# A change to a kernel

A Trainium2 kernel in raw Bass. Each change is traced through the code before it is run; then its result is given, and at the end why.

## The kernel

This version passes the check below. Parts that the changes do not touch are left out, as marked.

~~~python
import numpy as np
from contextlib import ExitStack, contextmanager
import concourse.bass as bass
from concourse import mybir
F32 = mybir.dt.float32
I32 = mybir.dt.int32
BF16 = mybir.dt.bfloat16
ALU = mybir.AluOpType
ACT = mybir.ActivationFunctionType
AX = mybir.AxisListType.X
P = 128
NB = 128
S = 64
D = 64
TILES = NB * S // P
IT = 16
# ... lines 17 to 22 left out
        self.ctx = ctx
        self.bank = [ctx.enter_context(nc.psum_tensor(f"bank{i}", [P, 512], F32)) for i in range(8)]
# ... lines 25 to 29 left out
        self.ident, self.ones, self.upto, self.before, self.iota = c["ident"], c["ones"], c["upto"], c["before"], c["iota"]
        self.falling, self.heads, self.halves, self.own_tile, self.own_half = c["falling"], c["heads"], c["halves"], c["own_tile"], c["own_half"]
        self.of_image, self.same_image, self.pick_row = c["of_image"], c["same_image"], c["pick_row"]
        self.minus_image, self.eight = c["minus_image"], c["eight"]
    def sb(self, name, shape, dt=F32, ctx=None):
        n = self.built[name] = self.built.get(name, 0) + 1
        return (ctx or self.ctx).enter_context(self.nc.sbuf_tensor(name if n == 1 else f"{name}_{n}", list(shape), dt))
# ... lines 37 to 106 left out
    sp = np.zeros((4, KQ, KYG, KX, 2, GI))
# ... lines 108 to 161 left out
def fno_prelude(t, d, f):
# ... lines 163 to 166 left out
    with ExitStack() as ctx:
        sb = lambda name, shape: t.sb("fp_" + name, shape, ctx=ctx)
# ... lines 169 to 176 left out
        with t.stage("even_in", "odd_in", "small_in", "fold_done", "fold_turned", "s_done", "s_moved", "b_sum", "qb_done", "own", "even_kept", "odd_kept", "proj_kept", "proj_ready") as \
                (block, even_in, odd_in, small_in, fold_done, fold_turned, s_done, s_moved, b_sum, qb_done, own, even_kept, odd_kept, proj_kept, proj_ready):
            raw_in, kept = (even_in, odd_in), (even_kept, odd_kept)
# ... lines 180 to 248 left out
        sb = lambda name, shape: t.sb("f_" + name, shape, ctx=ctx)
# ... lines 250 to 260 left out
def fno(t, d, ranks):
# ... lines 262 to 268 left out
    with ExitStack() as ctx:
# ... lines 270 to 272 left out
        sb = lambda name, shape, dt=F32: t.sb("f_" + name, shape, dt, ctx=ctx)
# ... lines 274 to 296 left out
        with t.stage(*names) as (block, g_loaded, x0_done, x0_moved, x1_done, x1_moved, lift_done, lift_moved, q0_done, q0_moved,
# ... lines 298 to 379 left out
            def _(p):
                for k in range(SEND_STEPS):
                    p.wait_ge(placed, k // PART_STEPS + 1)
                    p.wait_ge(rows_in[k // PART_STEPS % 2], 16 * (k // PART_STEPS // 2 + 1))
                    p.wait_ge(y_done, send_at(k) + 1)
                    ranks.send(p, k, 0, STEP_COLS // 2, sent[k % HD_SENDS])
                    p.wait_ge(y_done, send_at(k) + 4)
                    ranks.send(p, k, STEP_COLS // 2, STEP_COLS, sent[k % HD_SENDS])
                for j in range(HD_SENDS):
                    p.wait_ge(sent[j], 16 * STEP_COLS * SEND_STEPS // HD_SENDS)
                p.sem_inc(scattered, 1)
            @block.tensor
            def _(pe):
# ... lines 393 to 422 left out
                def mix(u, half):
                    gi, l = u // LAYERS, u % LAYERS
                    for k4 in range(KX // 4):
# ... lines 426 to 434 left out
                        for j in range(4):
                            kx = k4 * 4 + j
                            for r in range(2):
                                for kg in range(KYG):
                                    for q in range(2):
# ... lines 440 to 443 left out
                                        lo = (1 - r) * CH
# ... lines 445 to 550 left out
            def _(act):
# ... lines 552 to 612 left out
                def in_modes(u, ch):
                    for b in range(4):
# ... lines 615 to 617 left out
                        act.activation(dst, t.bank[6 + b % 2][:, 0:288].rearrange("p (k m b) -> p k m b", k=KYG, b=2), ACT.Copy).then_inc(e_moved, 1)
                def head(gi):
                    act.wait_ge(q_added, CHUNKS * LAYERS * (gi + 1))
                    for hf in range(2):
                        act.activation(qa[:, hf, :], qa[:, hf, :], ACT.Relu, bias=f.qb[:, 0:1]).then_inc(relu_done, 1)
                    for n in range(2):
                        act.wait_ge(o_done, 2 * gi + n + 1)
                        act.activation(hq[:, n * 8:(n + 1) * 8, :], t.bank[n][:, :].rearrange("p (k d) -> p k d", d=D), ACT.Identity, bias=const["q2_b_rep"][:, 0:1]).then_inc(o_moved, 1)
# ... lines 626 to 646 left out
            def _(v):
                c = Chain(v, own)
                def rank_part(n):
# ... lines 650 to 659 left out
                    lo, hi = rank_items(n)
# ... lines 661 to 720 left out
        def _(act):
            if centre:
                act.wait_ge(centred, 1)
            act.activation(tmp, base, ACT.Square).then_inc(squared, 1)
            act.wait_ge(var_ready, 1)
            act.activation(var, var, ACT.Sqrt).then_inc(std_ready, 1)
def turn_stage(t, src, dst):
    nc = t.nc
    with t.stage("turned", "moved") as (block, turned, moved):
        G = src.shape[1] // GT
        @block.tensor
        def _(pe):
            for g in range(G):
                if g >= 2:
                    pe.wait_ge(moved, g - 1)
                for k in range(GT):
                    last = pe.transpose(t.bank[g % 2][0:D, k * P:(k + 1) * P], src[:, g * GT + k, :], t.ident[:, :])
                last.then_inc(turned, 1)
        @block.scalar
        def _(act):
            for g in range(G):
                act.wait_ge(turned, g + 1)
                act.activation(dst[0:D, g * 512:(g + 1) * 512], t.bank[g % 2][0:D, :], ACT.Copy).then_inc(moved, 1)
def l0_attention(t, q_w):
    nc = t.nc
    with ExitStack() as ctx:
# ... lines 747 to 752 left out
            def _(v):
                v.memset(att[:], 0.0)
        with nc.Fori(0, STEPS) as it:
# ... lines 756 to 758 left out
            with t.stage("q_done", "q_moved", "s_done", "a_ready", "v_done", "h_added") as (block, q_done, q_moved, s_done, a_ready, v_done, h_added):
                @block.tensor
                def _(pe):
                    def values(g):
                        pe.wait_ge(a_ready, g + 1)
                        if g >= 2:
                            pe.wait_ge(h_added, g - 1)
# ... lines 766 to 768 left out
                    for g in range(G):
                        if g >= 2:
                            pe.wait_ge(q_moved, g - 1)
                        pe.matmul(t.bank[g % 2][0:D, :], q_w, xt[0:D, g * 512:(g + 1) * 512], start=True, stop=True).then_inc(q_done, 1)
# ... lines 773 to 783 left out
                def _(act):
                    for g in range(G):
                        if g >= 2:
                            act.wait_ge(v_done, g - 1)
                        act.wait_ge(s_done, g + 1)
                        for hf in range(2):
                            r = slice(hf * S, hf * S + S)
                            sc = t.bank[2 + g % 2][r, :].rearrange("p (k c) -> p k c", c=P)[:, :, r]
                            last = act.activation(att[r, g % 2, :, r], sc, ACT.Sigmoid)
                        last.then_inc(a_ready, 1)
                @block.vector
                def _(v):
                    def add(g):
                        v.wait_ge(v_done, g + 1)
                        hg = t.h[:, bass.ds(it * IT + g * GT, GT), :]
                        v.tensor_tensor(hg, hg, t.bank[4 + g % 2][:, 0:GT * D].rearrange("p (k d) -> p k d", d=D), ALU.add).then_inc(h_added, 1)
                    for g in range(G):
                        v.wait_ge(q_done, g + 1)
# ... lines 802 to 857 left out
class TopTwoGate:
    def __init__(self, t, ctx, gw):
        self.t, self.gw = t, gw
        self.b = GateBuffers(t, ctx, "e1", TILES, 8)
# ... lines 862 to 888 left out
class ImageGate:
# ... lines 890 to 907 left out
    def vector(self, v, c, bank, l_done, gates):
# ... lines 909 to 916 left out
        load, over = b.p1[:, 0, :], b.p2[:, 0, :]
        c.link(v.tensor_scalar(load, t.bank[3][:, 0:8], float(S), None, ALU.mult))
        c.link(v.tensor_scalar(over, load, self.cap, None, ALU.is_gt))
# ... lines 920 to 922 left out
        c.link(v.tensor_tensor(load, load, over, ALU.mult))
# ... lines 924 to 977 left out
def experts(t, name, make_gate, E, F, act_fn, w1, b1, w2, b2, pick, base, finish, gain=None, shift=None, beside=None):
# ... lines 979 to 984 left out
    with ExitStack() as ctx:
        sb = lambda n, shape: t.sb(f"{name}_{n}", shape, ctx=ctx)
# ... lines 987 to 999 left out
        h_bank, g_bank, y_bank, o_bank, l_bank = t.bank[0:4], t.bank[4:6], t.bank[6], t.bank[7], t.bank[2]
        gate_sems = [n for n in ("shifted", "exped", "picked", "counted", "mean_ready", "logit_done", "shares", "load_done", "apart", "spread_ready", "g_done")]
# ... lines 1002 to 1020 stand in the diff
            def _(pe):
                def turn_in(j):
# ... lines 1023 to 1064 left out
                def seconds(p):
                    g, v = p // pairs, p % pairs
                    if v == 0:
                        if g >= 1:
                            pe.wait_ge(y_moved, g)
                        pe.matmul(y_bank[0:D, :], b2[0:E, :], gate_t[0:E, g % 2, :], start=True, stop=False, skip_group_check=True)
                    pe.wait_ge(gated, 2 * p + 2)
                    for j in range(2):
                        n = 2 * p + j
                        half = slice(j * D, j * D + D)
                        pe.matmul(y_bank[half, :], w2[:, 2 * v + j, :], hid[:, n % HR, :], start=(j == 1 and v == 0), stop=(v == pairs - 1), skip_group_check=True).then_inc(y_done, 1)
# ... lines 1076 to 1112 left out
            def _(act):
# ... lines 1114 to 1122 left out
                for i in range(CK):
                    squares(i)
                    root(i)
                    for j in range(4 * i, 4 * i + 4):
                        act.wait_ge(xt_turned, j + 1)
                        act.activation(xt[:, j * 512:(j + 1) * 512], t.bank[j % 2][:, :], ACT.Copy).then_inc(xt_moved, 1)
                gate.scalar(act)
                def turned_gates(g):
# ... lines 1131 to 1133 left out
                    act.activation(gate_t[:, g % 2, :], o_bank[:, :], ACT.Copy).then_inc(gt_moved, 1)
                def move_out(g):
# ... lines 1136 to 1138 left out
                    act.activation(yt[:, g % 2, :], y_bank[:, :], ACT.Copy).then_inc(y_moved, 1)
                turned_gates(0)
                for n in range(GS * units):
# ... lines 1142 to 1151 left out
                    act.activation(hid[:, n % HR, :], h_bank[n % 4][:, :], act_fn, bias=b1[:, s:s + 1]).then_inc(u_moved, 1)
# ... lines 1153 to 1161 left out
            def _(v):
                c = Chain(v, own)
                def norm_in(i):
                    hi = t.h[:, i * IT:(i + 1) * IT, :]
                    c.link(v.tensor_reduce(mean[:], hi, AX, ALU.add))
# ... lines 1167 to 1171 left out
                    v.tensor_tensor(x[:, :, 0, :], hi, bc(mean[:], D), ALU.add).then_inc(centred, 1)
# ... lines 1173 to 1199 left out
                def add_out(i):
                    hi = t.h[:, i * IT:(i + 1) * IT, :]
                    c.link(v.tensor_tensor(hi, hi, acc[:, i * IT:(i + 1) * IT, :], ALU.add))
                def guard_out(i):
                    hi = t.h[:, i * IT:(i + 1) * IT, :]
                    ai, lo, to = acc[:, i * IT:(i + 1) * IT, :], x[:, :, 0, :], sq[:]
                    big = 3.4028234663852886e38
                    c.link(v.tensor_scalar(to, ai, 0.0, 1e4, ALU.is_gt, ALU.mult))
                    c.link(v.tensor_scalar(lo, ai, 0.0, -1e4, ALU.is_lt, ALU.mult))
# ... lines 1209 to 1222 left out
                def norm_out_c(i):
                    hi, ai = t.h[:, i * IT:(i + 1) * IT, :], acc[:, i * IT:(i + 1) * IT, :]
# ... lines 1225 to 1258 left out
def dense_stage(t, src_t, w, dst, width, base=None, K=D + 1):
    per = 512 // width if width > D else GT
    IT = dst.shape[1]
    with t.stage("m_done", "m_moved") as (block, m_done, m_moved):
        @block.tensor
        def _(pe):
            for g in range(IT // per):
                if g >= 2:
                    pe.wait_ge(m_moved, g - 1)
                for k in range(per):
                    n = g * per + k
                    last = pe.matmul(t.bank[g % 2][:, k * width:(k + 1) * width], src_t[0:K, n * P:(n + 1) * P], w, start=True, stop=True)
                last.then_inc(m_done, 1)
        @block.vector
        def _(v):
            for g in range(IT // per):
                v.wait_ge(m_done, g + 1)
                b = t.bank[g % 2][:, 0:per * width].rearrange("p (k d) -> p k d", d=width)
                if base is None:
                    v.tensor_copy(dst[:, g * per:(g + 1) * per, :], b).then_inc(m_moved, 1)
                else:
                    v.tensor_tensor(dst[:, g * per:(g + 1) * per, :], b, base[:, g * per:(g + 1) * per, :], ALU.add).then_inc(m_moved, 1)
# ... lines 1281 to 1328 left out
            def _(act):
                for n in range(2 * G):
                    act.wait_ge(low_done, n + 1)
                    if n >= 2:
                        act.wait_ge(e_used, n - 1)
                    act.activation(sbuf(n, ex), sbuf(n, low), ACT.Exp).then_inc(ex_done, 1)
# ... lines 1335 to 1385 left out
        def _(pe):
            for g in range(G):
                if g >= 2:
                    pe.wait_ge(m_moved, g - 1)
                pe.matmul(t.bank[g % 2][0:D, :], w, xt[0:D + 1, g * 512:(g + 1) * 512], start=True, stop=True).then_inc(m_done, 1)
        @block.scalar
        def _(act):
            for g in range(G):
                act.wait_ge(m_done, g + 1)
                act.activation(dst[0:D, g * 512:(g + 1) * 512], t.bank[g % 2][0:D, :], func).then_inc(m_moved, 1)
# ... lines 1396 to 1404 left out
        def _(v):
            v.memset(xt[D:D + 1, :], 1.0)
            v.memset(qt[D:D + 1, :], 1.0)
            v.memset(va[:, :, D:D + 1], 1.0)
    return x, y, z, xt, qt, va
def l2_attention(t, wq, wkv, g1, b1, w1, w2, g2, b2):
    nc = t.nc
    with ExitStack() as ctx:
        x, y, z, xt, qt, va = attention_buffers(t, ctx, "a2")
        with nc.Fori(0, STEPS) as it:
# ... lines 1415 to 1421 left out
            act_dense_stage(t, xt, w1, qt, ACT.Gelu)
# ... lines 1423 to 1428 left out
        def _(v):
            v.tensor_tensor(out, a, b, ALU.add)
def l3_attention(t, n1, wq, wkv, wo, n2):
    nc = t.nc
    with ExitStack() as ctx:
        x, y, z, xt, qt, va = attention_buffers(t, ctx, "a3")
        with nc.Fori(0, STEPS) as it:
# ... lines 1436 to 1439 left out
            linear_attention(t, xt, wq, wkv, qt, y, va, z)
            turn_stage(t, z, xt)
# ... lines 1442 to 1452 stand in the diff
        sb = lambda name, shape: t.sb("a1_" + name, shape, ctx=ctx)
        x = sb("x", [P, GP, 2, D])
# ... lines 1455 to 1460 left out
        wsum = sb("wsum", [D + 1, NH])
        ks = sb("k", [P, 2, NH, S])
# ... lines 1463 to 1468 stand in the diff
        at = sb("at", [P, 2, 4, P])
        ot = sb("ot", [P, 2, GP, S])
        sg = sb("sg", [P, GP, S])
        y = sb("y", [P, GP, S])
        sums, den_b, turn_b, q_b, any_b, out_b = t.bank[0:2], t.bank[2], t.bank[3], t.bank[4:6], t.bank[6], t.bank[7]
# ... lines 1474 to 1480 stand in the diff
            def _(v):
                v.memset(xt[D:D + 1, :, :, :], 1.0)
# ... lines 1483 to 1493 stand in the diff
            @block.vector
            def _(v):
# ... lines 1496 to 1516 left out
                def gated(g):
                    v.wait_ge(sg_done, g + 1)
                    if g >= 1:
                        v.wait_ge(fan_done, g)
                    v.tensor_tensor(y[:], ot[:, g % 2], sg[:], ALU.mult).then_inc(y_ready, 1)
                def add(g):
                    v.wait_ge(fan_done, g + 1)
                    hg = t.h[:, g * GP:(g + 1) * GP, :]
                    v.tensor_tensor(hg, hg, any_b[:, :].rearrange("p (k d) -> p k d", d=D), ALU.add).then_inc(h_added, 1)
                c.link(v.tensor_reduce(wsum[:], wq.rearrange("p (h w) -> p h w", w=D), AX, ALU.add))
                v.tensor_scalar(wsum[:], wsum[:], -1.0, None, ALU.mult).then_inc(wsum_ready, 1)
                centre(0)
                variance(0)
                scaled(0)
# ... lines 1531 to 1540 stand in the diff
                        g, r = k // GP, k % GP
                        if g + 1 < GROUPS and r == 3 and i == 2:
                            centre(g + 1)
                        if g + 1 < GROUPS and r == 3 and i == 7:
                            variance(g + 1)
                        if g + 1 < GROUPS and r == 3 and i == 13:
# ... lines 1547 to 1553 stand in the diff
            @block.scalar
            def _(act):
                def turned_in(g, j):
                    act.wait_ge(xt_turned, 2 * g + j + 1)
                    if g >= 2:
                        act.wait_ge(out_done, GP * (g - 1))
                    b = any_b[:, :].rearrange("p (k m q i) -> p k m q i", k=4, m=2, q=Q4)
                    now = slice(4 * j, 4 * j + 4)
                    act.activation(xt[0:D, g % 2, now, :], any_b[0:D, :].rearrange("p (k s) -> p k s", k=4), ACT.Copy)
                    for m in range(2):
                        act.activation(xq[0:D, g % 2, now].rearrange("p k (q m i) -> p m k q i", q=Q4, m=2)[:, m], b[0:D, :, m], ACT.Copy)
                    for m in range(2):
                        r = slice(m * D, (m + 1) * D)
                        last = act.activation(xk[r, g % 2, now, :], any_b[r, :].rearrange("p (k m s) -> p m k s", k=4, m=2)[:, m], ACT.Copy)
                    last.then_inc(xt_moved, 1)
                def keys(k):
                    act.wait_ge(xt_moved, k // 4 + 1)
                    if k >= 2:
                        act.wait_ge(sum_done, I16 * (k - 1))
# ... lines 1573 to 1578 stand in the diff
                def root(g):
                    act.wait_ge(var_ready, g + 1)
                    act.activation(var[:], var[:], ACT.Sqrt).then_inc(std_ready, 1)
                def exp1(k):
                    act.wait_ge(sum_done, I16 * (k + 1))
                    act.activation(ex[:], sums[k % 2][:, :], ACT.Exp, scale=-0.125).then_inc(ex_done, 1)
                def log(k):
                    act.wait_ge(den_done, k + 1)
                    act.activation(ln[:], den_b[:, :], ACT.Ln, bias=1.0).then_inc(ln_done, 1)
                def exp2(k):
                    act.wait_ge(add_done, k + 1)
                    if k >= 2:
                        act.wait_ge(out_done, k - 1)
                    act.activation(a[:, k % 2].rearrange("p h s -> p (h s)"), sums[k % 2][:, :], ACT.Exp, scale=-0.125).then_inc(a_done, 1)
                def values(k):
                    act.wait_ge(vf_done, k + 1)
                    if k >= 2:
                        act.wait_ge(out_done, k - 1)
                    for m in range(2):
                        last = act.activation(vf[:, k % 2, :, m, :], any_b[:, :].rearrange("p (h w) -> p h w", w=D), ACT.Copy, scale=t.of_image[:, m:m + 1])
                    last.then_inc(vf_moved, 1)
                def backs(k):
                    act.wait_ge(vb_done, k + 1)
                    act.activation(vb[:, k % 2].rearrange("p m c w -> p (m c w)"), any_b[:, :], ACT.Copy).then_inc(vb_moved, 1)
                def move(k):
                    act.wait_ge(turn_done, k + 1)
                    if k >= 2:
                        act.wait_ge(out_done, k - 1)
                    for m in range(2):
                        last = act.activation(at[:, k % 2, :, m * S:(m + 1) * S].rearrange("p c (q i) -> p c q i", q=Q4),
                                              turn_b[:, :].rearrange("p (c q m i) -> p m c q i", q=Q4, m=2, i=I16)[:, m], ACT.Copy)
                    last.then_inc(at_moved, 1)
                def outs(k):
                    act.wait_ge(out_done, k + 1)
                    if k >= 2 * GP and k % GP == 0:
                        act.wait_ge(y_ready, k // GP - 1)
                    act.activation(ot[:, k // GP % 2, k % GP, :], out_b[:, k % 2 * S:k % 2 * S + S], ACT.Copy).then_inc(o_moved, 1)
                def gate(g):
                    act.wait_ge(o_moved, GP * (g + 1))
                    if g >= 1:
                        act.wait_ge(y_ready, g)
                    act.activation(sg[:], ot[:, g % 2], ACT.Sigmoid, scale=1.702).then_inc(sg_done, 1)
                squares(0)
                root(0)
# ... lines 1623 to 1651 stand in the diff
            @block.tensor
            def _(pe):
                free = [None]
                def take_any(then):
                    if free[0] is not None:
# ... lines 1657 to 1661 left out
                    for n in range(4):
                        last = pe.transpose(any_b[:, n * P:(n + 1) * P], x[:, 4 * j + n].rearrange("p a d -> p (a d)"), t.ident[:, :])
                    last.then_inc(xt_turned, 1)
# ... lines 1665 to 1671 stand in the diff
                    last.then_inc(q_done, 1)
                def offsets(k):
                    pe.wait_ge(ks_done, k + 1)
                    if k >= 2:
                        pe.wait_ge(a_done, k - 1)
# ... lines 1677 to 1686 stand in the diff
                    if k >= 1:
                        pe.wait_ge(ln_done, k)
                    pe.matmul(den_b[:, :], t.same_image[:, :], ex[:], start=True, stop=True).then_inc(den_done, 1)
                def add_log(k):
                    pe.wait_ge(ln_done, k + 1)
                    pe.matmul(sums[k % 2][:, :], t.eight[:, :], ln[:], start=False, stop=True, skip_group_check=True).then_inc(add_done, 1)
                def values(k):
                    pe.wait_ge(xt_moved, k // 4 + 1)
                    take_any((vf_moved, k + 1))
                    pe.matmul(any_b[:, :], xq[:, k // GP % 2, k % GP, :], wvf, start=True, stop=True).then_inc(vf_done, 1)
                def backs(k):
                    take_any((vb_moved, k + 1))
# ... lines 1699 to 1701 left out
                    last.then_inc(vb_done, 1)
                def turn(k):
                    pe.wait_ge(a_done, k + 1)
                    if k >= 1:
                        pe.wait_ge(at_moved, k)
                    for n in range(4):
                        last = pe.transpose(turn_b[:, n * P:(n + 1) * P], a[:, k % 2, 2 * n:2 * n + 2, :].rearrange("p e s -> p (e s)"), t.ident[:, :])
                    last.then_inc(turn_done, 1)
                def out(k):
                    pe.wait_ge(at_moved, k + 1)
                    pe.wait_ge(vf_moved, k + 1)
                    pe.wait_ge(vb_moved, k + 1)
                    if k >= 2:
                        pe.wait_ge(o_moved, k - 1)
                    dst = out_b[:, k % 2 * S:k % 2 * S + S]
                    for e in range(NH):
                        pe.matmul(dst, vf[:, k % 2, e].rearrange("p m w -> p (m w)"), a[:, k % 2, e, :], start=(e == 0), stop=False, skip_group_check=True)
                    for n in range(4):
                        for m in range(2):
                            last = pe.matmul(dst[m * D:(m + 1) * D, :], vb[:, k % 2, m, n, :], at[:, k % 2, n, m * S:(m + 1) * S], start=False, stop=(n == 3), skip_group_check=True)
                    last.then_inc(out_done, 1)
                def fan_in(g):
                    pe.wait_ge(y_ready, g + 1)
                    take_any((h_added, g + 1))
# ... lines 1726 to 1729 left out
                    last.then_inc(fan_done, 1)
# ... lines 1731 to 1734 left out
                for k in range(TILES + 1):
                    g, r = k // GP, k % GP
                    for i in range(I16):
# ... lines 1738 to 1763 left out
LISTED = EDGES + NODES
COLS = LISTED // P
RUN = 64
CHUNKS_E = LISTED // (P * RUN)
ROWS = LISTED // RUN
HD, EX = 4, 4
# ... lines 1770 to 1774 left out
class Scatter:
# ... lines 1776 to 1779 left out
    def fetch(self, sp, step, loaded):
        sp.dma_start(self.idx[:], self.place[:, bass.ds(step * self.n, self.n)]).then_inc(loaded, 16)
        sp.dma_start(self.rows[:], self.edges[:, bass.ds(step * self.n, self.n), :]).then_inc(loaded, 16)
    def fetch_all(self, sp, loaded):
        sp.dma_start(self.idx[:], self.place).then_inc(loaded, 16)
        sp.dma_start(self.rows[:], self.edges).then_inc(loaded, 16)
        sp.wait_ge(loaded, 32)
    def send_some(self, p, first, count, sent):
        for k in range(first, first + count):
            p.indirect_dma_start(out=self.dst, out_offset=bass.IndirectOffsetOnAxis(ap=self.idx[:, k:k + 1], axis=0),
                                 in_=self.rows[:, k, :], in_offset=None).then_inc(sent, 16)
    def send(self, p, sent):
        for k in range(self.n):
            p.indirect_dma_start(out=self.dst, out_offset=bass.IndirectOffsetOnAxis(ap=self.idx[:, k:k + 1], axis=0),
                                 in_=self.rows[:, k, :], in_offset=None).then_inc(sent, 16)
        p.wait_ge(sent, 16 * self.n)
PARTS = 4
QC = COLS // PARTS
# ... lines 1798 to 1807 left out
def rank_items(n):
# ... lines 1809 to 1817 left out
    lo = start + sum(per[m % 4] for m in range(origin, n))
    return min(lo, end), min(lo + per[n % 4], end)
class EdgeRank:
    def __init__(self, t, ctx, d):
        sb = lambda name, shape, dt=F32: t.sb("r_" + name, shape, dt, ctx=ctx)
# ... lines 1823 to 1828 left out
        self.key = sb("key", [P, COLS], BF16)
# ... lines 1830 to 1856 left out
    def send(self, p, k, lo, hi, sent):
        for j in range(lo, hi):
            at = k % PART_STEPS * STEP_COLS + j
            p.indirect_dma_start(out=self.dst, out_offset=bass.IndirectOffsetOnAxis(ap=self.pos[:, k // PART_STEPS, at:at + 1], axis=0),
                                 in_=self.rows[:, k // PART_STEPS % 2, at, :], in_offset=None).then_inc(sent, 16)
def clamp_edges(t, d, rank):
    with ExitStack() as ctx:
        sb = lambda name, shape, dt=F32: t.sb("s_" + name, shape, dt, ctx=ctx)
        edges = sb("edges", [P, COLS, 2], I32)
        node, source, mask = [sb(k, [P, COLS]) for k in ("node", "source", "mask")]
        low = sb("low", [P, COLS], I32)
        minus = sb("minus", [1, 2], I32)
        with t.stage("f_loaded", "own", "clamped", "sent") as (block, loaded, own, clamped, sent):
            @block.sync
            def _(sp):
                sp.dma_start(edges[:], d["edges"]).then_inc(loaded, 16)
                sp.wait_ge(clamped, 1)
                sp.dma_start(d["listed"], edges[:]).then_inc(sent, 16)
                sp.dma_start(d["sorted2"][0:1, :], minus[:]).then_inc(sent, 16)
                sp.wait_ge(sent, 32)
            @block.vector
            def _(v):
# ... lines 1879 to 1881 left out
                v.wait_ge(loaded, 16)
# ... lines 1883 to 1895 left out
def find_starts(t, d, start):
    with ExitStack() as ctx:
        where = t.sb("s_where", [P, TILES], I32, ctx=ctx)
        with t.stage("pool_sent", "f_loaded", "sent") as (block, gathered, loaded, sent):
            @block.gpsimd
            def _(p):
                p.wait_ge(loaded, 16)
                for k in range(TILES):
                    p.indirect_dma_start(out=start[:, 0, k:k + 1], out_offset=None, in_=d["place2"],
                                         in_offset=bass.IndirectOffsetOnAxis(ap=where[:, k:k + 1], axis=0)).then_inc(gathered, 16)
                p.wait_ge(gathered, 16 * TILES)
            @block.sync
            def _(sp):
                sp.dma_start(where[:], d["place1"][0:NODES].rearrange("(k p) -> p k", p=P), allow_slow_non_contiguous=True).then_inc(loaded, 16)
                sp.wait_ge(gathered, 16 * TILES)
                sp.dma_start(d["starts"][0:NODES].rearrange("(k p) -> p k", p=P), start[:, 0, :], allow_slow_non_contiguous=True).then_inc(sent, 16)
                sp.wait_ge(sent, 16)
                sp.dma_start(start[:, 1, :], d["starts"][1:NODES + 1].rearrange("(k p) -> p k", p=P), allow_slow_non_contiguous=True).then_inc(sent, 16)
                sp.wait_ge(sent, 32)
def graph_attention(t, d, start, wg, att_src, att_dst, b_gat, gamma, beta, scores):
    nc = t.nc
    NEG = -1e30
    with ExitStack() as outer:
        tails = t.sb("g_tails", [P, CHUNKS_E, 3, 20], ctx=outer)
        with ExitStack() as ctx:
# ... lines 1921 to 1928 left out
                def _(v):
                    c = Chain(v, own)
                    c.link(v.tensor_copy(tab_w[:, 0:16], wg))
                    for n, a in enumerate((att_src, att_dst)):
                        c.link(v.tensor_tensor(prod[:], wg, a, ALU.mult))
                        c.link(v.tensor_reduce(tab_w[:, 16 + HD * n:16 + HD * (n + 1)], prod[:].rearrange("p (h e) -> p h e", e=EX), AX, ALU.add))
            with nc.Fori(0, STEPS) as it:
# ... lines 1936 to 1938 left out
                with t.stage("sent") as (block, sent):
                    @block.sync
                    def _(sp):
                        sp.dma_start(d["table"].rearrange("(i k p) f -> i p k f", p=P, k=IT)[bass.ds(it, 1)].squeeze(0), tab[:]).then_inc(sent, 16)
                        sp.wait_ge(sent, 16)
# ... lines 1944 to 1963 left out
            def chunk(fetched, now):
                with t.stage("f_loaded", "own", "staged", "pool_gathered", "em", "ee_ready", "st_ready", "sent") as (block, loaded, own, staged, gathered, em, ee_ready, st_ready, sent):
# ... lines 1966 to 1968 left out
                        def _(p):
                            p.wait_ge(staged, 1)
                            p.indirect_dma_start(out=g0[:, k_in, :], out_offset=None, in_=d["table"], in_offset=bass.IndirectOffsetOnAxis(ap=first[:, k_in:k_in + 1], axis=0)).then_inc(gathered, 16)
                            for j in range(RUN):
                                p.indirect_dma_start(out=g[:, k_in, j, :], out_offset=None, in_=d["table"], in_offset=bass.IndirectOffsetOnAxis(ap=idx[:, k_in, j:j + 1], axis=0)).then_inc(gathered, 16)
                            p.wait_ge(gathered, 16 * (RUN + 1))
                    @block.sync
                    def _(sp):
                        if fetched is not None:
                            for dst, off in ((es, 1), (ep, 0)):
                                src = flat2[off:off + LISTED, :].rearrange("(c p j) w -> c p j w", p=P, j=RUN)[bass.ds(c_in, 1)].squeeze(0)
                                sp.dma_start(dst[:, k_in], src).then_inc(loaded, 16)
                            sp.wait_ge(loaded, 32)
                        if now is not None:
                            sp.wait_ge(st_ready, 1)
                            sp.dma_start(d["states"].rearrange("(c p j) f -> c p (j f)", p=P, j=RUN)[bass.ds(now[0], 1)].squeeze(0), st[:].rearrange("p j h f -> p (j h f)")).then_inc(sent, 16)
                            sp.wait_ge(sent, 16)
                    @block.vector
                    def _(v):
                        c = Chain(v, own)
                        if fetched is not None:
                            v.wait_ge(loaded, 32)
# ... lines 1991 to 2014 left out
                        kept = keep[:].unsqueeze(1).broadcast_to([P, HD, RUN])
# ... lines 2016 to 2039 left out
                        def _(act):
                            act.wait_ge(em, 1)
                            act.activation(r[:], r[:], ACT.Exp).then_inc(ee_ready, 1)
                            act.activation(e[:], e[:], ACT.Exp).then_inc(ee_ready, 1)
# ... lines 2044 to 2048 left out
        with ExitStack() as ctx:
# ... lines 2050 to 2058 left out
                def _(pe):
                    for n in range(CHUNKS_E):
                        if n >= 2:
                            pe.wait_ge(moved, n - 1)
                        for k in range(3):
                            last = pe.transpose(t.bank[n % 2][0:20, k * P:(k + 1) * P], tails[:, n, k, :], t.ident[:, :])
                        last.then_inc(turned, 1)
                @block.vector
                def _(v):
                    for n in range(CHUNKS_E):
                        v.wait_ge(turned, n + 1)
                        v.tensor_copy(line[:, :, n * P:(n + 1) * P], t.bank[n % 2][0:20, 0:3 * P].rearrange("p (k r) -> p k r", r=P)).then_inc(moved, 1)
# ... lines 2071 to 2087 left out
                def _(act):
                    act.wait_ge(diffs, 1)
                    act.activation(ww[:], ww[:], ACT.Exp).then_inc(exped, 1)
                    act.activation(line[:, 1, :], line[:, 1, :], ACT.Exp).then_inc(exped, 1)
            with t.stage("turned", "moved", "own", "sent") as (block, turned, moved, own, sent):
                @block.tensor
                def _(pe):
                    for n in range(CHUNKS_E):
                        if n >= 2:
                            pe.wait_ge(moved, n - 1)
                        for k in range(2):
                            last = pe.transpose(t.bank[n % 2][:, k * 20:(k + 1) * 20], back[:, k, n * P:(n + 1) * P], t.ident[0:20, 0:20])
                        last.then_inc(turned, 1)
# ... lines 2101 to 2113 left out
                def _(sp):
                    sp.wait_ge(own, 2)
                    dst = d["carries"][1:ROWS + 1, :].rearrange("(c p) f -> p c f", p=P)
                    sp.dma_start(dst, co[:].rearrange("p c h f -> p c (h f)")).then_inc(sent, 16)
                    sp.dma_start(d["carries"][0:1, :], ww[0:1, 0:ST]).then_inc(sent, 16)
                    sp.wait_ge(sent, 32)
# ... lines 2120 to 2135 left out
                def _(p):
                    p.wait_ge(staged, 1)
                    for k in range(TILES):
                        p.indirect_dma_start(out=se[:, k].rearrange("p h f -> p (h f)"), out_offset=None, in_=d["states"], in_offset=bass.IndirectOffsetOnAxis(ap=end[:, k:k + 1], axis=0)).then_inc(gathered, 16)
                        p.indirect_dma_start(out=sc[:, k].rearrange("p h f -> p (h f)"), out_offset=None, in_=d["carries"], in_offset=bass.IndirectOffsetOnAxis(ap=row[:, 1, k:k + 1], axis=0)).then_inc(gathered, 16)
                    p.wait_ge(gathered, 32 * TILES)
                @block.scalar
                def _(act):
                    act.wait_ge(diffs, 1)
                    act.activation(wa[:], wa[:], ACT.Exp).then_inc(exped, 1)
                    act.activation(wb[:], wb[:], ACT.Exp).then_inc(exped, 1)
                    act.wait_ge(var_ready, 1)
                    act.activation(s2[:], s2[:], ACT.Sqrt).then_inc(std_ready, 1)
# ... lines 2149 to 2196 left out
def shape_constants():
# ... lines 2198 to 2208 left out
    c["own_tile"] = row[:, None] // 2 == np.arange(TILES)
    c["own_half"] = row[:, None] % 2 == row // S
    image, query, from_image = (row // 16) % 2, row % 16, row // 64
# ... lines 2212 to 2218 stand in the diff
def rows(v):
    return np.tile(v[None], (P, 1))
def with_bias(w, b):
    return np.concatenate([w, b[None]], 0)
def experts_in(w1):
    E, _, F = w1.shape
# ... lines 2225 to 2227 left out
def experts_out(w2):
    E, F, _ = w2.shape
    return w2.reshape(E * F // P, P, D).transpose(1, 0, 2)
def tower_layout(inp):
    w = {}
    w["a0_q"] = inp["L0_attn_q_weight"]
    for key, pre, gate in (("e0", "L0_ffn_", None), ("e1", "L1_ffn_", None)):
# ... lines 2235 to 2247 left out
    w["pick_pairs"] = np.concatenate([two, rest(two), two, rest(two)], 0)
    w["e0_gate"], w["e0_gate_b"] = inp["L0_ffn_gate_w"], rows(inp["L0_ffn_gate_b"])
    w["e1_gate"] = inp["L1_ffn_router_w"].T
# ... lines 2251 to 2273 left out
def edge_layout(edge_index):
    loops = np.arange(NODES, dtype=edge_index.dtype)
    listed = np.concatenate([np.stack([loops, loops]), edge_index], 1)
    return np.ascontiguousarray(listed.T).reshape(P, COLS, 2)
def load_stage(t, pairs):
    with t.stage("f_loaded") as (block, loaded):
        @block.sync
        def _(sp):
            for dst, src in pairs:
                sp.dma_start(dst[:], src).then_inc(loaded, 16)
            sp.wait_ge(loaded, 16 * len(pairs))
def vit_tower(nc, const, fno_in, weights, edges, out):
    with ExitStack() as ctx:
# ... lines 2287 to 2292 left out
        for name, shape, dt in (("listed", [P, COLS, 2], I32), ("sorted1", [LISTED, 2], I32), ("sorted2", [LISTED + 1, 2], I32),
# ... lines 2294 to 2309 left out
        l0_attention(t, w["a0_q"][:])
        with ExitStack() as side:
# ... lines 2312 to 2321 stand in the diff
        graph_attention(t, d, start, w["gat_w"][:], w["gat_src"][:], w["gat_dst"][:], w["gat_b_gat"][:], w["gat_ln_gamma"][:], w["gat_ln_beta"][:], scores)
        experts(t, "e3", lambda ctx: ScoreGate(t, ctx, scores[:]), 4, 128, ACT.Gelu, w["e3_w1"], w["e3_b1"], w["e3_w2"], w["e3_b2"], w["pick_half"], None, "add")
        with t.stage("sent") as (block, sent):
            @block.sync
            def _(sp):
                sp.dma_start(out, t.h[:]).then_inc(sent, 16)
                sp.wait_ge(sent, 16)
# ... lines 2329 to 2349 left out
~~~

## The check

Each version is built for the chip and then run in the instruction-level simulator with its race detector on. The run must end, and the outputs must be finite and agree with the reference within bounds. A version can fail by a data race, a semaphore race, a deadlock, NaN or inf, wrong values, a read of memory that it has not written, or a refusal by the build. The simulator fills memory that was never written with NaN and refuses most reads of bytes that still belong to an earlier tile.

## Change 1, to the kernel above

~~~diff
--- before.py
+++ after.py
@@ -1002,19 +1002,22 @@
         with t.stage(*names, *gate_sems, "f_loaded", "pool_first0", "pool_first1") as (block, own, centred, squared, var_ready, std_ready, x_ready, xt_turned, xt_moved, l_done, each_ready,
                                              gt_turned, gt_moved, u_done, u_moved, g_spread, gated, y_done, y_moved, o_done, o_used, *_, loaded, sent0, sent1):
             if beside is not None:
-                @block.sync
-                def _(sp):
-                    beside.fetch_all(sp, loaded)
+                scatter, first_send, sends = beside
+                if first_send == 0:
+                    @block.sync
+                    def _(sp):
+                        scatter.fetch_all(sp, loaded)
                 @block.gpsimd
                 def _(p):
-                    p.wait_ge(loaded, 32)
-                    rounds = FIRST_SENDS // STEP_SENDS
+                    if first_send == 0:
+                        p.wait_ge(loaded, 32)
+                    rounds = sends // STEP_SENDS
                     for n in range(rounds):
                         if n < 2 * GS:
                             p.wait_ge(xt_moved, n // 2 + 1)
                         else:
                             p.wait_ge(y_done, (n - 2 * GS) * GS * units // (rounds - 2 * GS) + 1)
-                        beside.send_some(p, n * STEP_SENDS, STEP_SENDS, (sent0, sent1)[n % 2])
+                        scatter.send_some(p, first_send + n * STEP_SENDS, STEP_SENDS, (sent0, sent1)[n % 2])
                     p.wait_ge(sent0, 16 * STEP_SENDS * (rounds // 2))
                     p.wait_ge(sent1, 16 * STEP_SENDS * (rounds // 2))
             @block.tensor
@@ -1442,11 +1445,14 @@
             dense_stage(t, xt, wo, z[:], D, base=x[:])
             norm_stage(t, z[:], x[:], 1e-6, centre=False, gain=n2, add_src=True)
             add_stage(t, h, h, x[:])
-TILE_SENDS = 28
-FIRST_SENDS = 320
+TILE_SENDS = 25
+FIRST_SENDS = 352
+ACT_SLOTS = 2
 STEP_SENDS = 4
 def l1_attention(t, wq, wk, wvf, wvb, fan, fan_b, by_row):
     nc, NH, Q4, I16, RD, GP = t.nc, 8, 4, 16, 3, 8
+    V16 = I16 - ACT_SLOTS
+    step_of = lambda n: n // V16 * I16 + n % V16
     GROUPS = TILES // GP
     SENDS = 8
     with ExitStack() as ctx:
@@ -1463,6 +1469,8 @@
         vf = sb("vf", [P, 2, NH, 2, D])
         vb = sb("vb", [P, 2, 2, 4, D])
         top = sb("top", [P, RD, Q4, NH * S])
+        over = sb("over", [P, ACT_SLOTS, Q4, NH, S])
+        qs = sb("qs", [P, 2, ACT_SLOTS, NH * Q4])
         ex = sb("ex", [P, 512])
         ln = sb("ln", [P, 512])
         a = sb("a", [P, 2, NH, S])
@@ -1474,7 +1482,7 @@
         own_xt = lambda k, m: xt[:, k // GP % 2, k % GP, m * S:(m + 1) * S]
         names = ["own", "centred", "squared", "var_ready", "std_ready", "x_ready", "xt_turned", "xt_moved",
                  "wsum_ready", "ks_done", "q_done", "top_done", "sum_done", "ex_done", "den_done", "ln_done", "add_done", "a_done",
-                 "turn_done", "at_moved", "vf_done", "vf_moved", "vb_done", "vb_moved", "out_done", "o_moved", "sg_done", "y_ready", "fan_done", "h_added"]
+                 "turn_done", "at_moved", "vf_done", "vf_moved", "vb_done", "vb_moved", "out_done", "o_moved", "sg_done", "y_ready", "fan_done", "h_added", "over_done", "qs_ready"]
         names += [f"pool_row{n}" for n in range(SENDS)]
         with t.stage("z") as (block, z):
             @block.vector
@@ -1483,11 +1491,11 @@
                 v.memset(xq[D:D + 1, :, :, :], 1.0)
         with t.stage(*names) as (block, own, centred, squared, var_ready, std_ready, x_ready, xt_turned, xt_moved,
                                  wsum_ready, ks_done, q_done, top_done, sum_done, ex_done, den_done, ln_done, add_done, a_done,
-                                 turn_done, at_moved, vf_done, vf_moved, vb_done, vb_moved, out_done, o_moved, sg_done, y_ready, fan_done, h_added, *sent):
+                                 turn_done, at_moved, vf_done, vf_moved, vb_done, vb_moved, out_done, o_moved, sg_done, y_ready, fan_done, h_added, over_done, qs_ready, *sent):
             @block.gpsimd
             def _(p):
                 for k in range(TILES):
-                    p.wait_ge(top_done, I16 * k + 1)
+                    p.wait_ge(top_done, V16 * k + 1)
                     by_row.send_some(p, FIRST_SENDS + k * TILE_SENDS, TILE_SENDS, sent[k % SENDS])
                 for one in sent:
                     p.wait_ge(one, 16 * TILE_SENDS * TILES // SENDS)
@@ -1531,10 +1539,10 @@
                 for k in range(TILES):
                     v.wait_ge(ks_done, k + 1)
                     v.wait_ge(q_done, k + 1)
-                    for i in range(I16):
-                        n = k * I16 + i
+                    for i in range(V16):
+                        n = k * V16 + i
                         if n >= RD:
-                            v.wait_ge(sum_done, n - RD + 1)
+                            v.wait_ge(sum_done, step_of(n - RD) + 1)
                         q = q_b[k % 2][:, :].rearrange("p (h q i) -> p i q h", h=NH, q=Q4)[:, i].unsqueeze(3).broadcast_to([P, Q4, NH, S])
                         kk = ks[:, k % 2].unsqueeze(1).broadcast_to([P, Q4, NH, S])
                         v.tensor_tensor(top[:, n % RD].rearrange("p q (h s) -> p q h s", s=S), q, kk, ALU.max).then_inc(top_done, 1)
@@ -1547,7 +1555,7 @@
                             scaled(g + 1)
                         if g >= 1 and r == 1 and i == 4:
                             gated(g - 1)
-                        if g >= 1 and r == 1 and i == 14:
+                        if g >= 1 and r == 1 and i == 13:
                             add(g - 1)
                 gated(GROUPS - 1)
                 add(GROUPS - 1)
@@ -1573,6 +1581,21 @@
                     for e in range(NH):
                         last = act.activation(ks[:, k % 2, e, :], xk[:, k // GP % 2, k % GP, :], ACT.Copy, scale=wk[:, e:e + 1])
                     last.then_inc(ks_done, 1)
+                def over_keys(k, part):
+                    slot, q = part // Q4, part % Q4
+                    if part == 0:
+                        act.wait_ge(q_done, k + 1)
+                        act.wait_ge(ks_done, k + 1)
+                        held = q_b[k % 2][:, :].rearrange("p (n i) -> p i n", i=I16)[:, V16:I16, :]
+                        act.activation(qs[:, k % 2], held, ACT.Copy).then_inc(qs_ready, 1)
+                        act.wait_ge(qs_ready, k + 1)
+                    if q == 0 and k >= 1:
+                        act.wait_ge(sum_done, I16 * (k - 1) + V16 + slot + 1)
+                    for e in range(NH):
+                        at_q = e * Q4 + q
+                        last = act.activation(over[:, slot, q, e, :], ks[:, k % 2, e, :], ACT.Relu, scale=-1.0, bias=qs[:, k % 2, slot, at_q:at_q + 1])
+                    if q == Q4 - 1:
+                        last.then_inc(over_done, 1)
                 def squares(g):
                     act.wait_ge(centred, g + 1)
                     act.activation(sq[:], x[:, :, 0, :], ACT.Square).then_inc(squared, 1)
@@ -1623,29 +1646,40 @@
                 turned_in(0, 0)
                 keys(0)
                 turned_in(0, 1)
+                def over_some(k, lo, hi):
+                    if k < TILES:
+                        for part in range(lo, hi):
+                            over_keys(k, part)
                 for k in range(TILES + 1):
                     g, r = k // GP, k % GP
                     if k >= 1:
                         exp1(k - 1)
+                    over_some(k, 0, 1)
+                    if k >= 1:
                         log(k - 1)
+                    over_some(k, 1, 2)
                     if g >= 1 and r == 1:
                         gate(g - 1)
                     if k >= 1:
                         exp2(k - 1)
                     if g + 1 < GROUPS and r == 3:
                         squares(g + 1)
+                    over_some(k, 2, 4)
                     if k < TILES:
                         values(k)
                     if g + 1 < GROUPS and r == 3:
                         root(g + 1)
                     if k >= 1:
                         move(k - 1)
+                    over_some(k, 4, 5)
                     if k < TILES:
                         backs(k)
                     if k + 1 < TILES:
                         keys(k + 1)
+                    over_some(k, 5, 6)
                     if k >= 1:
                         outs(k - 1)
+                    over_some(k, 6, 8)
                     if g + 1 < GROUPS and 5 <= r < 7:
                         turned_in(g + 1, r - 5)
                 gate(GROUPS - 1)
@@ -1665,7 +1699,8 @@
                 def queries(k):
                     pe.wait_ge(xt_moved, k // 4 + 1)
                     if k >= 2:
-                        pe.wait_ge(top_done, I16 * (k - 1))
+                        pe.wait_ge(top_done, V16 * (k - 1))
+                        pe.wait_ge(over_done, ACT_SLOTS * (k - 1))
                     for e in range(NH):
                         for m in range(2):
                             last = pe.matmul(q_b[k % 2][m * D:(m + 1) * D, e * S:(e + 1) * S], wq[:, e * D:(e + 1) * D], own_xt(k, m), start=True, stop=True)
@@ -1677,10 +1712,14 @@
                     pe.matmul(sums[k % 2][:, :], t.minus_image[:, :], ks[:, k % 2].rearrange("p h s -> p (h s)"), start=True, stop=False, skip_group_check=True)
                     pe.matmul(sums[k % 2][:, :], xq[:, k // GP % 2, k % GP, :], wsum[:].unsqueeze(2).broadcast_to([D + 1, NH, S]), start=False, stop=False, skip_group_check=True)
                 def step(k, i):
-                    n = k * I16 + i
-                    pe.wait_ge(top_done, n + 1)
+                    n = k * V16 + i
+                    if i < V16:
+                        pe.wait_ge(top_done, n + 1)
+                    else:
+                        pe.wait_ge(over_done, ACT_SLOTS * k + i - V16 + 1)
                     for q in range(Q4):
-                        last = pe.matmul(sums[k % 2][32 * q:32 * q + 32, :], t.pick_row[:, i, :], top[:, n % RD, q, :], start=False, stop=(i == I16 - 1), skip_group_check=True)
+                        rhs = top[:, n % RD, q, :] if i < V16 else over[:, i - V16, q].rearrange("p h s -> p (h s)")
+                        last = pe.matmul(sums[k % 2][32 * q:32 * q + 32, :], t.pick_row[:, i, :], rhs, start=False, stop=(i == I16 - 1), skip_group_check=True)
                     last.then_inc(sum_done, 1)
                 def den(k):
                     pe.wait_ge(ex_done, k + 1)
@@ -2212,7 +2251,7 @@
     c["of_image"] = image[:, None] == np.arange(2)
     c["same_image"] = image[:, None] == image
     col = np.arange(32)
-    c["minus_image"] = -1.0 * (from_image[:, None] == image[None, :])
+    c["minus_image"] = np.where(query < 16 - ACT_SLOTS, -1.0, 1.0)[None, :] * (from_image[:, None] == image[None, :])
     c["eight"] = 8.0 * np.eye(P)
     c["pick_row"] = 2.0 * ((from_image[:, None, None] == (col // 16)[None, None]) & (np.arange(16)[None, :, None] == (col % 16)[None, None]))
     return {k: np.ascontiguousarray(v.astype(f32)) for k, v in c.items()}
@@ -2312,10 +2351,11 @@
             by_row = Scatter(t, side, "by_row", COLS, d["place2"].rearrange("(p c) w -> p (c w)", p=P),
                              d["sorted1"].rearrange("(p c) w -> p c w", p=P), d["sorted2"])
             experts(t, "e0", lambda ctx: TopOneGate(t, ctx, w["e0_gate"][:], w["e0_gate_b"][:]), 8, 256, ACT.Relu, w["e0_w1"], w["e0_b1"], w["e0_w2"], w["e0_b2"], w["pick"], None, "guard",
-                    beside=by_row)
+                    beside=(by_row, 0, FIRST_SENDS))
             l1_attention(t, w["a1_q"][:], w["a1_k"][:], w["a1_vf"][:], w["a1_vb"][:], w["a1_out"][:], w["a1_out_b"][:], by_row)
-        find_starts(t, d, start)
-        experts(t, "e1", lambda ctx: TopTwoGate(t, ctx, w["e1_gate"][:]), 8, 64, ACT.Gelu, w["e1_w1"], w["e1_b1"], w["e1_w2"], w["e1_b2"], w["pick_pairs"], "kept", "add")
+            find_starts(t, d, start)
+            experts(t, "e1", lambda ctx: TopTwoGate(t, ctx, w["e1_gate"][:]), 8, 64, ACT.Gelu, w["e1_w1"], w["e1_b1"], w["e1_w2"], w["e1_b2"], w["pick_pairs"], "kept", "add",
+                    beside=(by_row, FIRST_SENDS + TILES * TILE_SENDS, COLS - FIRST_SENDS - TILES * TILE_SENDS))
         l2_attention(t, w["a2_q"][:], w["a2_kv"][:], w["a2_ln1_g"][:], w["a2_ln1_b"][:], w["a2_w1"][:], w["a2_w2"][:], w["a2_ln2_g"][:], w["a2_ln2_b"][:])
         experts(t, "e2", lambda ctx: ImageGate(t, ctx, w["e2_gate"][:]), 8, 128, ACT.Gelu, w["e2_w1"], w["e2_b1"], w["e2_w2"], w["e2_b2"], w["pick_half"], "own", "norm", w["e2_gamma"][:], w["e2_beta"][:])
         l3_attention(t, w["a3_norm1"][:], w["a3_q"][:], w["a3_kv"][:], w["a3_out"][:], w["a3_norm2"][:])
~~~

### Trace

1. Hunks in order.
- `experts`: `beside` becomes `(scatter, first_send, sends)`; the fetch and its wait run only for `first_send == 0`. Touches `loaded`, `sent0`, `sent1`.
- Constants: `TILE_SENDS` 25, `FIRST_SENDS` 352, `ACT_SLOTS` 2, so V16 = 14.
- `l1_attention`: new buffers `over` and `qs`, new semaphores `over_done` and `qs_ready`.
- Pool: the wait becomes `V16 * k + 1`.
- Vector: 14 trips per tile, wait through `step_of`, `add` moved from i 14 to 13.
- Scalar: new `over_keys`, called in pieces by `over_some`.
- Tensor: `queries` and `step` get new waits and a second moving operand.
- `minus_image` gets a sign per column.
- Tower: `find_starts` and e1 move inside `side`; e1 gets the remaining sends.

2. Do the sends cover all columns? TILES = 128*64/128 = 64. The old split was 320 + 64*28 = 2112; the new one is 352 + 64*25 = 1952. If COLS is 2112, e1 sends 160, starting at 1952. The rounds are 352/4 = 88 and 160/4 = 40, both even. The final waits are 16*4*44 = 2816 and 16*4*20 = 1280, equal to the increments on each semaphore. In l1 each of 8 semaphores gets 8 tiles * 25 * 16 = 3200, which is what `16 * TILE_SENDS * TILES // SENDS` gives.

3. Can the pool queue in e1 wait for ever? GS is not printed; 64 tiles in groups of four give 16. For n = 31 the wait is `xt_moved` 16, and the loop over CK = 4 blocks of four gives 16 increments. For n = 39 it is 7*16*units//8 + 1 = 14*units + 1, below the total of 16*units. It ends, and rounds - 2*GS = 8 is not zero.

4. Who writes `idx` and `rows` before e1 reads them? `fetch_all` in e0 fills the whole scatter, and `side` now stays open through e1, so the bytes are not released. `find_starts` reads `place1` and `place2` and writes `starts`; it does not touch `sorted2`, which later sends still fill. The first printed consumer of the list through `d` after that is `graph_attention`, after e1.

5. Space: `over` is 2*4*8*64*4 = 16384 bytes per partition and `qs` is 512. The scatter also stays live during e1. The weight and gate sizes are left out, so the total cannot be formed; e0 held the same scatter with F = 256 against 64 in e1.

6. Vector ring. The slot is n % 3. For n = 3 the wait is step_of(0)+1 = 1. For n = 14 (k = 1, i = 0) it is step_of(11)+1 = 12. For n = 17 it is step_of(14)+1 = 17, which is step (1,0), the user of slot 14 % 3 = 2 = 17 % 3. For n = 895 it is step_of(892): 63*16 + 10, plus 1 = 1019. PE counts 16 per tile in `sum_done`, so every wait names the right step. The hooks at i = 2, 4, 7, 13 are all below 14.

7. Arithmetic. For i < 14 the sum is 2 max(q,k) - Σk - Σq, which is |q-k|. For i of 14 and 15 the operand is Relu(-k + q) = max(q,k) - k, so 2 relu + Σk - Σq is needed. `minus_image` gives +1 on columns with query >= 14, along the stationary operand's column axis, which is the output partition 32*q + 16*m + i. Its remainder mod 16 is i, so the sign falls on the right rows. The `wsum` term stays negative, as both forms require.

8. Layout of `qs`. Vector reads column h*64 + q*16 + i. `held` splits columns as (n i), with n = h*4 + q, and takes i 14..15: shape [P, 2, 32], equal to `qs[:, k % 2]`. `at_q = e * Q4 + q` matches. `over[:, i - V16, q]` flattened as (h s) is [P, 512], the shape of `sums`. The bias is a [P,1] fp32 operand in SBUF and the scale is an immediate, both legal for an ACTIVATE.

9. Does Scalar read its own writes too early? `qs` is followed by `act.wait_ge(qs_ready, k + 1)`, and `ks` by the wait on `ks_done`. The overwrite of `over` at slot 0 waits for 16(k-1)+15, the completion of step (k-1,14); slot 1 waits for 16k. `keys(k + 1)` overwrites the `ks` half read by `over_keys(k-1)`; its wait on `sum_done` 16*k includes step (k-1,15), which followed `over_done`. `qs[k % 2]` is covered by `exp1(k-1)` in the same way.

10. Is `q_b` overwritten under Scalar's read? `queries(k)` waits for `over_done` 2(k-1), meaning tiles through k-2; the copy to `qs` precedes those. The bank is safe against the PE write.

11. Is the read of `q_b` by Scalar safe beside Vector's? Both wait for `q_done` and `ks_done` at k+1, and then both read bank 4 + k%2 on all partitions. Vector may be in one of its early reads of the tile when Scalar copies `held`; nothing orders them. The Trainium skill's PSUM page says that ScalarE-read against VectorE-read on one bank and quadrant raises a collision on the chip. Neither access writes, so there is no conflicting value for a detector of memory races to find; whether this simulator counts two reads as a bank conflict is not shown. This stays open as the main risk.

12. Deadlock through Scalar's order. step(k,14) needs part 3 of `over`, which comes after `exp2(k-1)`, hence after `add_log(k-1)`. step(k,15) needs part 7, after `values(k)`, `move(k-1)`, `backs(k)`, `keys(k+1)` and `outs(k-1)`. So PE must issue `out(k-1)` and `backs(k)` before step(k,15). Those calls stand in lines 1738 to 1763, left out. `keys(k+1)` needs `sum_done` 16k, already reached at `exp1(k-1)`. In tile 0 the pieces need only `values(0)` and `backs(0)`. At k = 64 `over_some` does nothing. No printed line closes a cycle.

13. `add(g-1)` at i = 13 waits for `fan_done`. Vector has by then issued all 14 tops of tile k, so PE has what it needs from Vector in that tile; its last two steps need Scalar alone. `gated(g-1)` at i = 4 needs `gate(g-1)`, which precedes part 2. The `squares` and `root` calls need Vector trips 2 and 7, which need steps up to 4 only. These close.

14. Weighing. Counts, signs, indices and reuse waits agree. The riskiest new access is Scalar's read of `held`: its overwrite is closed by `pe.wait_ge(over_done, ACT_SLOTS * (k - 1))`, while its overlap with Vector's read of the same bank is closed by no line. Next come the unseen place of `out(k-1)` and the SBUF total. The forecast is a pass, with a bank conflict as the leading alternative.

Verdict before the run: it passes the check (chance of passing: 66 in 100).

### Result

The version failed with a data race.

~~~text
PsumBankConflict: PSUM bank conflict (core 0): Activation READ(bank4) and the earlier DVE READ(bank4) both use PSUM bank 4, partitions 0-31, and nothing orders them: the earlier instruction is DVE instruction #4342 and engine Activation is only synchronized with DVE instructions through #4337.
Prior Instruction I-54308 : DVE TensorTensor out=[dt.float32@a1_top_set+4096:[[6144, 128], [1, 2048]]] in=[dt.float32@bank4_set+2:[[512, 128], [16, 4], [64, 8], [0, 64]], dt.float32@a1_k_set:[[1024, 128], [0, 4], [1, 512]]] op=AluOpType.max  update:S[top_done]++1
Current Instruction I-56429 : ACT Activation wait:S[ks_done]>=1 out=[dt.float32@a1_qs_set:[[128, 128], [1, 64]]] in=[dt.float32@bank4_set+14:[[512, 128], [1, 2], [16, 32]], 0, 1, 0] func=ActivationFunctionType.Copy  update:S[qs_ready]++1
~~~

## Trying a fix

Step 11 found this fault: DVE #4342 is trip i = 2 (`bank4_set+2`) and Activation's `held` copy starts at `bank4_set+14`; the latter knows DVE only through #4337. One engine must make both reads, so Vector should fill `qs` and signal `qs_ready`.

~~~diff
--- before.py
+++ after.py
@@ -1540,4 +1540,6 @@
                     v.wait_ge(ks_done, k + 1)
                     v.wait_ge(q_done, k + 1)
+                    held = q_b[k % 2][:, :].rearrange("p (n i) -> p i n", i=I16)[:, V16:I16, :]
+                    v.tensor_copy(qs[:, k % 2], held).then_inc(qs_ready, 1)
                     for i in range(V16):
                         n = k * V16 + i
@@ -1585,8 +1587,5 @@
                     slot, q = part // Q4, part % Q4
                     if part == 0:
-                        act.wait_ge(q_done, k + 1)
                         act.wait_ge(ks_done, k + 1)
-                        held = q_b[k % 2][:, :].rearrange("p (n i) -> p i n", i=I16)[:, V16:I16, :]
-                        act.activation(qs[:, k % 2], held, ACT.Copy).then_inc(qs_ready, 1)
                         act.wait_ge(qs_ready, k + 1)
                     if q == 0 and k >= 1:
~~~

Scalar no longer reads `q_b`; all its readers are on Vector. Rewriting `qs[:, k % 2]` is ordered through `over_done` 2(k-1), `queries(k)` and `q_done` k+1. The new risk is a cycle, since Scalar now waits for Vector to enter tile k; the hooks of tile k-1 need only Scalar calls already issued, and `fan_in` likely precedes its last step. The SBUF total and the unseen Tensor order remain the main doubts. Chance of passing: 82 in 100.

The patched version passed the check.

The run confirms that moving the copy to Vector removes the conflict and that the new wait closes no cycle; the patched version was not run on a chip. The patch cures the fault. "One engine must make both reads" is too strong: a semaphore between the two engines' reads would also order them. Scalar gives up the copy, and part 0 of `over_keys` now waits for Vector to enter the tile. "`fan_in` likely precedes its last step" guesses at left-out lines, and what the hooks wait for stands partly in left-out lines too.

## Why change 1 failed

The rule, from the Trainium skill's PSUM page, goes by bank and quadrant, reads against reads included, so different columns do not help. Before the change only Vector read the query bank, and PE's writes were kept apart from it by `top_done` and `q_done`. On a chip, overlapping ScalarE and VectorE reads give wrong data and error 1004; that this kernel's reads overlap in time was not run.

The trace in hindsight. Step 11 found the pair, "nothing orders them", and quoted the chip rule, but then left it open: "whether this simulator counts two reads as a bank conflict is not shown". The check as printed does not name a PSUM bank conflict, but the page counts reads against reads as a hardware error, so the pair should have been weighed as a failure. That neither access writes was no comfort, since the conflict is over the bank and not over a value. Step 14 then ranked an unclosed conflict below a pass.

Step 10 is right for the PE write it asks about: `over_done` protects the bank's tile from PE, which says nothing of Vector. Steps 7 and 9 also hold, the signs and the reuse of `ks` among them.

Step 12's possible cycle is not in the patched version, which ran to its end with the same placing of parts.

To carry over. When a change puts accesses of two engines on one PSUM bank and quadrant, reads or writes, look for a wait that orders the two. For two readers, a shared producer semaphore such as `q_done` gives none, and disjoint columns do not help.
